# A change to a kernel

A Trainium2 kernel in raw Bass. Each change is traced through the code before it is run; then its result is given, and at the end why.

## The inputs

The reference program's inputs, by name, type and shape:

~~~text
L0_attn_x: float32 [16, 256, 128]
L0_attn_W_in: float32 [128, 256]
L0_attn_conv_x_w: float32 [4, 1, 128]
L0_attn_conv_x_b: float32 [128]
L0_attn_conv_z_w: float32 [4, 1, 128]
L0_attn_conv_z_b: float32 [128]
L0_attn_W_xdbl: float32 [128, 96]
L0_attn_W_dt: float32 [64, 128]
L0_attn_inv_dt: float32 [128]
L0_attn_D: float32 [128]
L0_attn_W_out: float32 [256, 128]
L0_attn_b_out: float32 [128]
L0_ffn_Wqkv: float32 [6, 128, 3072]
L0_ffn_q_scale: float32 [6, 64]
L0_ffn_k_scale: float32 [6, 64]
L0_ffn_Wo: float32 [6, 1024, 128]
L0_ffn_ln_g: float32 [6, 128]
L0_ffn_ln_b: float32 [6, 128]
L0_ffn_W1: float32 [6, 128, 682]
L0_ffn_b1: float32 [6, 682]
L0_ffn_W2: float32 [6, 341, 128]
L0_ffn_b2: float32 [6, 128]
~~~

## The kernel

This version passes the check below. Parts that the changes do not touch are left out, as marked.

~~~python
from contextlib import ExitStack
import numpy as np
import concourse.bass as bass
from concourse import mybir
ALU = mybir.AluOpType
ACT = mybir.ActivationFunctionType
AX_X = mybir.AxisListType.X
F32 = mybir.dt.float32
F32R = mybir.dt.float32r
P = 128
BATCH, SEQ, DIM = 16, 256, 128
TOKENS = BATCH * SEQ
GB = 2
GT = GB * SEQ
GROUPS = TOKENS // GT
TILES = TOKENS // P
DEPTH, HEADS, DH, WINDOW = 6, 16, 64, 32
INNER = HEADS * DH
PAIRS = HEADS // 2
FF = int(DIM * 4 * 2 / 3)
FCH = [(0, 128), (128, 128), (256, FF - 256)]
D_STATE, DT_RANK, D_CONV = 16, 64, 4
# ... lines 23 to 27 left out
UW = 2 * P + WINDOW
# ... lines 29 to 33 left out
AHEAD = 2
STATE_PE = {1: (0, 1), 2: (2, 3, 4), 5: (5,), 7: (6, 7), 9: ('xdbl',), 12: ('dt',)}
# ... lines 36 to 45 stand in the diff
QUADS = PAIRS // 2
KSLOT = 2
# ... lines 48 to 50 left out
CHUNKS = 8
# ... lines 52 to 67 left out
BACK = {"load": 10, "silu": 5, "mul": 8, "transpose": 9, "add": 9, "store": 12}
# ... lines 69 to 118 left out
def build(nc, x_in, W_in, W_xdbl, W_dt, W_out, mvec, Wqkv, Wo, W1, W2, lvec, tabs_c, mask_c, ident_c,
          headsum_c, conv_w, out):
    ctx = ExitStack()
    with ctx:
        def sb(name, shape, dt=F32):
            return ctx.enter_context(nc.sbuf_tensor(name, shape, dt))
        def seqs(ap):
            return ap.rearrange("p (b t) -> p b t", b=GB)
        def sem(name):
            return ctx.enter_context(nc.semaphore(name))
        xT = sb("xT", [P, TOKENS])
# ... lines 130 to 135 left out
        wv_h = sb("wv_h", [P, INNER], F32R)
        wv_l = sb("wv_l", [P, INNER], F32R)
        w1_h = sb("w1_h", [P, 2 * FF], F32R)
        w1_l = sb("w1_l", [P, 2 * FF], F32R)
# ... lines 140 to 142 left out
        xh = sb("xh", [P, 2, GB, SEQ], F32R)
        xl = sb("xl", [P, 2, GB, SEQ], F32R)
        ab = sb("ab", [P, 2, 2, GT])
        swp = sb("swp", [P, 2, GT])
        sm = sb("sm", [P, 2, 2, UW])
        pr = sb("pr", [P, 4, 2, 2, P + WINDOW])
        pt = sb("pt", [P, 4, 2, 2, P + WINDOW])
        xs2 = sb("xs2", [P, GT])
        rkb = sb("rkb", [P, KSLOT, GT])
        rkb_r = rkb[:, :, :].bitcast(F32R)
        xn_h = sb("xn_h", [P, GT], F32R)
        xn_l = sb("xn_l", [P, GT], F32R)
        gg = sb("gg", [P, 3, GT])
        xs = sb("xs", [P, GT])[:, :]
        xv, xn = gg[:, 0, :], gg[:, 1, :]
        tab = sb("tab", [P, 4, SEQ])
        ltab = sb("ltab", [P, 4, SEQ])
# ... lines 160 to 164 left out
        rsum = sb("rsum", [P, GT])
# ... lines 166 to 177 left out
        bank = [ctx.enter_context(nc.psum_tensor(f"bank{i}", [P, GT], F32)) for i in range(8)]
        k_dram = nc.dram_tensor("k_scratch", (2, 2, 4, GT), F32, kind="Internal").ap()
        c_dram = nc.dram_tensor("c_scratch", (2, D_STATE, GT), F32, kind="Internal").ap()
        s_dram = nc.dram_tensor("s_scratch", (P, TOKENS), F32, kind="Internal").ap()
        wide_f = wide[:, :, :].rearrange("p a n -> p (a n)")
        mx = bank[1][:, UW:UW + 4].rearrange("p (t i) -> p t i", t=2)
        pt_f, pr_f = (t[:, :, :, :, :].rearrange("p a b c d -> p (a b c d)") for t in (pt, pr))
# ... lines 185 to 198 stand in the diff
        u, z_act, delta, du = ([rot[:, i, :], rot[:, i + 1, :]] for i in (4, 6, 9, 11))
        xd, yy = rot[:, 8, :], rot[:, 13, :]
# ... lines 201 to 204 left out
        x_back = [raw[:, 0, :], raw[:, 1, :], ab[:, 0, 0, :], ab[:, 0, 1, :], ab[:, 1, 0, :], ab[:, 1, 1, :],
# ... lines 206 to 213 left out
        ln0_xT = sem("ln0_xT")
# ... lines 215 to 219 left out
        m_dA, m_dBu, m_scan, m_hC, m_acc, m_y, m_s, m_sout, m_sdma = (
            sem(f"m_{n}") for n in ("dA", "dBu", "scan", "hC", "acc", "y", "s", "sout", "sdma"))
        m_rl, m_du, m_w = (sem(f"m_{n}") for n in ("rl", "du", "w"))
# ... lines 223 to 227 left out
        x_hi, x_split = sem("x_hi"), sem("x_split")
# ... lines 229 to 239 left out
        xs_in, xs2_in = sem("xs_in"), sem("xs2_in")
        f_cen, f_xc, f_sq, f_var, f_ln, f_rstd, f_xn, f_gb, f_hi, f_split = (
            sem(f"f_{n}") for n in ("cen", "xc", "sq", "var", "ln", "rstd", "xn", "gb", "hi", "split"))
# ... lines 243 to 304 left out
        def chunk_views(c):
            if c in QK_CHUNKS:
                a = QK_CHUNKS.index(c)
                return (raw[:, c % 2, :].rearrange("p (r n) -> p r n", r=2), qk_chunk(wqk_h, a), qk_chunk(wqk_l, a))
            if c in V_CHUNKS:
                cols = slice(WC * V_CHUNKS.index(c), WC * V_CHUNKS.index(c) + WC)
                return raw[:, c % 2, :], wv_h[:, cols], wv_l[:, cols]
            cols = slice(FF * (c - 6), FF * (c - 6) + FF)
            return raw[:, c % 2, 0:FF], w1_h[:, cols], w1_l[:, cols]
        @block.sync
        def _(sp_e):
# ... lines 316 to 319 left out
            for dst, src in ((w_in, W_in),
                             (taps_c, conv_w[:, :].to_broadcast([P, D_CONV * 2 * P]).rearrange("p (k n) -> p k n", k=D_CONV)),
                             (ident[:, :], ident_c), (mv[:, :], mvec), (w_xdbl, W_xdbl), (w_dt[0:DT_RANK, :], W_dt)):
                sp_e.dma_start(dst, src).then_inc(consts_in, 16)
            load_x(1)
            for dst, src in ((w_out[:, :].rearrange("p (t c) -> p t c", t=2), W_out.rearrange("(t p) c -> p t c", p=P)),
                             (lv_all[:, :], lvec), (tab[:, :, :], tabs_c), (mask[:, :], mask_c),
                             (headsum[:, :, :], headsum_c)):
                sp_e.dma_start(dst, src).then_inc(later_in, 16)
            for g in range(2, GROUPS):
                load_x(g)
            def load_chunk(layer, c):
                done = layer * CHUNKS + c - 1
                if done > 0:
                    sp_e.wait_ge(w_lo, done)
                if c in QK_CHUNKS:
                    a = QK_CHUNKS.index(c)
                    for r in range(2):
                        cols = slice(INNER * r + 2 * P * a, INNER * r + 2 * P * a + 2 * P)
                        sp_e.dma_start(raw[:, c % 2, 2 * P * r:2 * P * r + 2 * P],
                                       Wqkv[bass.ds(layer, 1), :, cols].rearrange("l p n -> p (l n)"))\
                            .then_inc(raw_in[c % 2], 16)
                elif c in V_CHUNKS:
                    c0 = 2 * INNER + WC * V_CHUNKS.index(c)
                    sp_e.dma_start(raw[:, c % 2, :], Wqkv[bass.ds(layer, 1), :, c0:c0 + WC].rearrange("l p n -> p (l n)"))\
                        .then_inc(raw_in[c % 2], 16)
                else:
                    c0 = FF * (c - 6)
                    sp_e.dma_start(raw[:, c % 2, 0:FF], W1[bass.ds(layer, 1), :, c0:c0 + FF].rearrange("l p n -> p (l n)"))\
                        .then_inc(raw_in[c % 2], 16)
            def load_wo(layer):
                sp_e.dma_start(wo[:, :, :], Wo[bass.ds(layer, 1), :, :].rearrange("l (t p) c -> p (l t) c", p=P))\
                    .then_inc(wo_in, 16)
            def load_w2(layer):
                sp_e.dma_start(w2[:, 0:2, :], W2[bass.ds(layer, 1), 0:256, :].rearrange("l (t p) c -> p (l t) c", p=P))\
# ... lines 355 to 360 stand in the diff
                sp_e.dma_start(c_dram[g % 2, :, :], xd[DT_RANK + D_STATE:DT_RANK + 2 * D_STATE, :]).then_inc(c_kept, 16)
            def spread_C(n, g):
                if n == 0:
                    sp_e.wait_ge(c_kept, 16 * g + 16)
                after(sp_e, m_w, g, D_STATE, n + 1 - NC)
                sp_e.dma_start(cC[n % NC], c_dram[g % 2, n:n + 1, :].to_broadcast([P, GT])).then_inc(c_in[n % NC], 16)
            def store_s(g):
                sp_e.wait_ge(m_sout, g + 1)
                sp_e.dma_start(s_dram[:, g * GT:g * GT + GT], s_out).then_inc(m_sdma, 16)
            for c in range(2):
                load_chunk(0, c)
# ... lines 372 to 374 left out
            for g in range(GROUPS):
                for n in range(D_STATE):
# ... lines 377 to 391 stand in the diff
                    sp_e.dma_start(x_back[g].rearrange("p (t c) -> p t c", c=DIM), xv[:, 4 * g:4 * g + 4, :]).then_inc(s_in, 16)
                    sp_e.dma_start(sq[:, g, :], s_dram[:, g * GT:g * GT + GT]).then_inc(s_in, 16)
            def store(g):
                ov = out.rearrange("b (t p) c -> p (b t) c", p=P)
                sp_e.wait_ge(g_out, g + 1 + CREDIT)
# ... lines 397 to 402 stand in the diff
                    made = (n16 + (16 * q + j + 1))
                    sp_e.wait_ge(qk_mul, made)
                    for r in range(2):
                        sp_e.dma_start(swp[r:P:2, j % 2, :], ab[1 - r:P:2, j % 2, 1, :]).then_inc(swap_in[j % 2], 16)
# ... lines 407 to 414 left out
                def spread_k_norm(p, q):
# ... lines 416 to 421 left out
                    for i in range(2):
                        sp_e.dma_start(rkb[64 * i:64 * i + 64, p % KSLOT, :],
                                       k_dram[h, r, 2 * m + i:2 * m + i + 1, :].to_broadcast([64, GT]))\
                            .then_inc(kb_in[p % KSLOT], 16)
                def shift(q):
                    added = (n.n[1] + (q + 1))
                    src = seqs(xT[:, bass.ds(gs[1] * GT, GT)])
                    sp_e.wait_ge(at_add, added)
# ... lines 430 to 442 stand in the diff
                        shift_next(gs[2])
# ... lines 444 to 447 left out
                    if s == AT["k_out"][0] and nxt is not None:
                        keep_k_norms(0, nxt)
                    if s in SPREAD_STEPS and group_of(SPREAD_STEPS[s][0], o) is not None:
                        spread_k_norm(SPREAD_STEPS[s][1], group_of(SPREAD_STEPS[s][0], o))
                    if s in LOAD_AT.get(kind, ()):
                        load_chunk(nl, LOAD_AT[kind][s])
                    if kind == "last" and s == BACK["load"]:
                        load_back()
                    if kind == "drain" and s == BACK["store"]:
                        for g in range(GROUPS - 1):
                            store(g)
# ... lines 459 to 465 left out
            store(GROUPS - 1)
            sp_e.wait_ge(out_dma, 16 * GROUPS)
        @block.tensor
        def _(pe):
            def turn_x(g):
                after(pe, m_soft, g - 1, 1, 0)
                after(pe, m_rl, g - 1, 1, 0)
                if g > 0:
                    pe.wait_ge(ln0_xT, g)
                pe.wait_ge(ln0_xn, 4 * g + 4)
                for t in range(4):
                    mm = pe.transpose(bank[3][:, t * P:t * P + P], xtok[g][:, t, :], ident[:, :])
                mm.then_inc(ln0_tr, 1)
            def prelude(part, g, par):
                if isinstance(part, int):
                    src = seqs(xT[:, bass.ds(g * GT, GT)])
                    i, piece = part // 4, part % 4
                    k, lo, hi = ((1, 0, SEQ), (0, 1, SEQ), (2, 0, SEQ - 1), (3, 0, SEQ - 2))[piece]
                    if part == 0:
                        pe.wait_ge(ln0_xT, g + 1)
                    if piece == 0:
                        after(pe, m_silu, g, 2, i - 1)
                    mm = pe.matmul(seqs(bank[i][:, :])[:, :, lo:hi], w_conv[:, k, i * P:i * P + P],
                                   src[:, :, lo + k - 1:hi + k - 1], start=(piece == 0), stop=(piece == 3),
# ... lines 490 to 492 left out
                if part == "xdbl":
# ... lines 494 to 496 left out
                    pe.matmul(bank[2][0:96, :], w_xdbl, u[par], start=True, stop=True).then_inc(m_xdbl, 1)
                if part == "dt":
# ... lines 499 to 501 left out
                    pe.wait_ge(ln0_xT, min(g + 2, GROUPS))
# ... lines 503 to 511 left out
            def add_pair(k, g):
                after(pe, m_w, g, D_STATE, 2 * k + 2)
                if k not in SINGLE:
                    after(pe, m_hC, g, SUMS, summed(k + 1))
                if k == 0:
                    after(pe, m_y, g, 1, 0)
                parts = (2 * k, 2 * k + 1) if k in SINGLE else (2 * k + 1,)
                for n in parts:
                    mm = pe.matmul(bank[7][:, :], ident[:, :], hC[n % 4], start=(n in (0, 1) and n == parts[0]),
                                   stop=(n == D_STATE - 1))
                mm.then_inc(m_acc, 1)
            def state_out(g, par, more=True):
                after(pe, m_y, g, 1, 1)
                after(pe, m_xsplit, g, 1, 2 if more else 1)
                pe.matmul(bank[2][:, :], w_out[:, 0:P], yy, start=True, stop=False)
                pe.matmul(bank[2][:, :], w_out[:, P:2 * P], z_act[par], start=False, stop=True).then_inc(m_s, 1)
            def group(g, par, more):
# ... lines 529 to 533 left out
                for n in range(D_STATE):
                    if n + 2 < D_STATE:
                        spread_B(n + 2, g, par)
                    elif more:
                        spread_B(n + 2 - D_STATE, following, 1 - par)
                    if n >= 4 and n % 2 == 0:
                        add_pair(n // 2 - 2, g)
                    elif n in (0, 2) and g > 0:
                        add_pair(n // 2 + 6, before)
                    if n == STATE_AT["out"] and g > 0:
                        state_out(before, 1 - par)
# ... lines 545 to 555 left out
            for part in ("xdbl", "dt"):
                prelude(part, 0, 0)
# ... lines 558 to 567 stand in the diff
                pe.wait_ge(g_out, g - 1 + CREDIT)
                for t in range(4):
                    mm = pe.transpose(bank[g % 2][:, t * P:t * P + P], sq[:, g, t * P:t * P + P], ident[:, :])
# ... lines 571 to 579 stand in the diff
                              "var": (f_ln, n1, 1), "g": (f_gelu, n3, 3), "a": (f_h, n3, 3), "dn": (f_add, n1, 1)}
                    before = dict(zip(ROLES, (-3 if prev2 is not None else None, prev2, prev, cur)))
# ... lines 582 to 594 left out
                def project(j, q, bk):
                    if j == 0:
                        pe.wait_ge(x_split, n1 + (q + 1))
# ... lines 598 to 600 left out
                    three_pass(pe, bk[:, :], wqk_h[:, blk, :], wqk_l[:, blk, :],
                               xh[:, 1 - par, :, :].rearrange("p b t -> p (b t)"),
                               xl[:, 1 - par, :, :].rearrange("p b t -> p (b t)")).then_inc(qk_proj, 1)
                def make_v(s):
# ... lines 605 to 616 left out
                    for t in range(2):
                        mm = three_pass(pe, bank[3][:, t * VW:t * VW + VW], xh[:, xb, b, t * P:t * P + P],
                                        xl[:, xb, b, t * P:t * P + P], wv_h[:, cols], wv_l[:, cols])
                    mm.then_inc(v_proj, 1)
                def square_sums(k, q):
                    pe.wait_ge(qk_sq, n16 + (16 * q + 4 * k + 4))
                    for t in range(4):
                        mm = pe.matmul(bank[7][32 * t:32 * t + 32, :], headsum[:, k % 2, :],
# ... lines 625 to 681 left out
                def up(half, c, q, bk):
                    if half == 1 and c == 0:
# ... lines 684 to 687 left out
                    cols = slice(half * FF + c0, half * FF + c0 + cn)
                    three_pass(pe, bk[0:cn, :], w1_h[:, cols], w1_l[:, cols], xn_h[:, :], xn_l[:, :]).then_inc((f_a, f_g)[half], 1)
                def down(c, q):
                    cn = FCH[c][1]
                    if c == 0 and kind == "first":
# ... lines 693 to 697 left out
                def bank_work(s, whats):
                    k = sum(len(step) for step in BANK_STEPS[:s])
                    for b, (role, what, i, _) in enumerate(BANK_STEPS[s]):
# ... lines 701 to 713 left out
                        elif what in ("g", "a"):
                            up(("a", "g").index(what), i, q, bk)
                        elif what == "dn":
                            down(0, q)
# ... lines 718 to 723 stand in the diff
                    for role, c in due("down", s):
                        if c > 0 and group_of(role, o) is not None:
# ... lines 726 to 745 left out
            pe.wait_ge(w_lo, EARLY)
# ... lines 747 to 749 left out
        def _(act):
# ... lines 751 to 767 left out
            def x_store(g):
                act.wait_ge(ln0_tr, g + 1)
                act.activation(xT[:, g * GT:g * GT + GT], bank[3][:, :], ACT.Copy).then_inc(ln0_xT, 1)
# ... lines 771 to 779 left out
            def prelude(part, g, par):
                if part == "silu":
                    after(act, m_y, g, 1, -1)
                    after(act, m_s, g, 1, -1)
                    for i, o in enumerate((u[par], z_act[par])):
                        after(act, m_conv, g, 2, i + 1)
                        act.activation(o, bank[i][:, :], ACT.Silu, bias=mv[:, M_CXB + i:M_CXB + i + 1]).then_inc(m_silu, 1)
                    act.preload_act_table_set("natural_log_exp_and_others")
                if part == "xd":
# ... lines 789 to 791 left out
                    act.activation(xd[0:96, :], bank[2][0:96, :], ACT.Copy).then_inc(m_xd, 1)
                    act.activation(xd_h[par], bank[2][0:96, :], ACT.Copy).then_inc(m_xh, 1)
                if part == "soft":
                    after(act, m_dt, g, 1, 1)
                    after(act, m_delta, g, 1, 0)
                    act.activation(sp[0], bank[3][:, :], ACT.Abs, bias=mv[:, M_DT2:M_DT2 + 1]).then_inc(m_soft, 1)
# ... lines 798 to 801 left out
            def state_out(g):
                after(act, m_s, g, 1, 1)
                after(act, m_sdma, g, 16, 0)
                act.activation(s_out, bank[2][:, :], ACT.Identity, bias=mv[:, M_BO:M_BO + 1]).then_inc(m_sout, 1)
            def decay(n, g, par):
                if n == 0:
                    after(act, m_delta, g, 1, 1)
                after(act, m_scan, g, D_STATE, n - 3)
                act.activation(seqs(dA[n % 4])[:, :, 1:SEQ], seqs(delta[par])[:, :, 1:SEQ], ACT.Exp,
                               scale=-float(n + 1)).then_inc(m_dA, 1)
            def split_high(layer, c):
                total = 112 if c % 2 == 0 else 80
                due = {0: 32, 2: 64, 4: 96, 6: 112, 1: 32, 3: 48, 5: 64, 7: 80}[c]
                landed = total * layer + due
                act.wait_ge(raw_in[c % 2], landed)
                src, hi, _ = chunk_views(c)
                act.activation(hi, src, ACT.Copy).then_inc(w_hi, 1)
            def group(g, par, more):
                before = g - 1
                following = g + 1
                for n in range(D_STATE):
                    if n + AHEAD < D_STATE:
                        decay(n + AHEAD, g, par)
                    elif more:
# ... lines 826 to 831 stand in the diff
                        if n == LN_AT["rstd"]:
                            x_rstd(g + 2)
                        if n in (LN_AT["normal"], LN_AT["normal"] + 1):
                            x_normal(g + 2, ((0, 1), (2, 3))[n - LN_AT["normal"]])
                        if n == LN_AT["store"]:
                            x_store(g + 2)
# ... lines 838 to 845 stand in the diff
                prelude(part, 0, 0)
# ... lines 847 to 858 stand in the diff
                    act.wait_ge(qk_mul, n16 + (16 * q + j + 1))
                    if j % 4 == 0 and (cur is not None or j >= 8):
                        act.wait_ge(sq_part, n4 + (4 * q + j // 4 - 1))
                    act.activation(sq[:, j % NSQ, :], use_bank("qk", j)[:, :], ACT.Square).then_inc(qk_sq, 1)
                def probabilities(s):
# ... lines 864 to 868 left out
                    for i in range(2):
                        for t in range(2):
                            cs = slice(0, P) if t == 0 else slice(P, UW)
                            ins = act.activation(pr[:, s % 4, i, t, 0:P + WINDOW * t], sm[:, s % 2, i, cs], ACT.Exp,
# ... lines 873 to 875 left out
                def copy_outputs(p, q):
# ... lines 877 to 879 left out
                    act.activation(wide[:, p, :], bank[3][:, :], ACT.Copy).then_inc(o_sb, 1)
                def copy_v(i, q):
                    c, b = i // 2, i % 2
                    act.wait_ge(v_proj, n8 + (8 * q + i + 1))
                    act.activation(vtok[:, 2 * b:2 * b + 2, c * VW:c * VW + VW],
                                   bank[3][:, :].rearrange("p (t c) -> p t c", t=2), ACT.Copy).then_inc(v_sb, 1)
                def norms(h, q, ln):
# ... lines 887 to 894 left out
                        act.activation(rsum[:, :], rsum[:, :], ACT.Exp, scale=-0.5).then_inc(r_exp, 1)
                    if ln is not None:
# ... lines 897 to 903 stand in the diff
                    for c in range(3):
# ... lines 905 to 908 left out
                    act.preload_act_table_set("silu_and_others" if kind == "drain" else "natural_log_exp_and_others")
# ... lines 910 to 916 stand in the diff
                        copy_outputs(s // 2 - 3, cur)
                    if s in V_STEPS and group_of(V_STEPS[s][0], o) is not None:
                        copy_v(V_STEPS[s][1], group_of(V_STEPS[s][0], o))
                    if s in SPLIT_AT.get(kind, ()):
                        split_high(nl, SPLIT_AT[kind][s])
# ... lines 922 to 925 left out
                    if kind == "T2" and s == 1:
                        split_high(nl, 7)
                    if s == AT["centred"] and prev is not None:
                        act.wait_ge(f_cen, n1 + (prev + 1))
                        act.activation(xv, use_bank("cen", 0)[:, :], ACT.Square).then_inc(f_sq, 1)
                        act.activation(xn, use_bank("cen", 0)[:, :], ACT.Copy).then_inc(f_xc, 1)
                    if nxt is not None:
                        square(s, nxt)
# ... lines 934 to 936 left out
                    if s == AT["next_high"] and gs[2] is not None:
                        split_high_x(par)
                    if s == AT["ln_k"] and (nxt is not None or prev is not None):
                        norms(0, nxt, prev)
                    if s == AT["high"] and prev is not None:
                        act.wait_ge(f_gb, n1 + (prev + 1))
                        act.activation(xn_h[:, :], xn, ACT.Copy).then_inc(f_hi, 1)
                    if kind == "drain" and s == BACK["silu"]:
# ... lines 945 to 954 stand in the diff
        def _(pool):
            for i, c in enumerate(credited):
                pool.memset(credit[:, i:i + 1], 0.0).then_inc(c, CREDIT)
            def split_low(layer, c):
                made = layer * CHUNKS + c + 1
                pool.wait_ge(w_hi, made)
                src, hi, lo = chunk_views(c)
                pool.tensor_tensor(lo, src, hi.bitcast(F32), ALU.subtract).then_inc(w_lo, 1)
# ... lines 963 to 968 left out
            def weigh(n, g):
                after(pool, m_scan, g, D_STATE, n + 1)
                pool.wait_ge(c_in[n % NC], 16 * (g * D_STATE // NC + n // NC + 1))
# ... lines 972 to 976 left out
                if n % 2 and n // 2 not in SINGLE:
                    after(pool, m_w, g, D_STATE, n + 1)
                    pool.tensor_tensor(hC[n % 4], hC[n % 4], hC[n % 4 - 1], ALU.add).then_inc(m_hC, 1)
            def group(g, par, more):
                following = g + 1
                for n in range(D_STATE):
# ... lines 983 to 994 stand in the diff
                def normalise(e, q):
                    count = (n16 + (16 * q + e + 1))
                    pool.wait_ge(p_rden, count)
                    ins = pool.tensor_tensor(pr[:, e % 4, :, :, :], pr[:, e % 4, :, :, :],
                                             rden[:, e, :, :].rearrange("p t i -> p i t").unsqueeze(3)
                                             .to_broadcast([P, 2, 2, P + WINDOW]), ALU.mult)
                    ins.then_inc(p_norm, 1)
                def rotate(j, q):
                    pool.wait_ge(swap_in[j % 2], z256 + (256 * q + 32 * (j // 2) + 32))
                    pool.wait_ge(qk_mul, n16 + (16 * q + j + 1))
                    pool.tensor_tensor(rot[:, PAIRS * (j % 2) + j // 2, :], ab[:, j % 2, 0, :], swp[:, j % 2, :],
# ... lines 1006 to 1022 left out
                def split_low_x(buf):
                    made = (n1 + 3 if cur is not None else n1 + 2)
                    pool.wait_ge(x_hi, made)
                    pool.tensor_tensor(xl[:, buf, :, :], seqs(xs2[:, :]), xh[:, buf, :, :].bitcast(F32), ALU.subtract)\
                        .then_inc(x_split, 1)
                def low(q):
# ... lines 1029 to 1034 stand in the diff
                        normalise(s - 2, cur)
                    if s < 2 and cur is not None:
                        rotate(s + 14, cur)
                    if s >= 2 and nxt is not None:
                        rotate(s - 2, nxt)
                    if s - 1 in SPLIT_AT.get(kind, ()):
                        split_low(nl, SPLIT_AT[kind][s - 1])
                    if kind == "T2" and s in (1, 2):
                        split_low(nl, 5 + s)
# ... lines 1044 to 1046 left out
                    if s == AT["next_low"] and gs[2] is not None:
                        split_low_x(par)
                    if prev is not None:
                        if s == AT["norm"]:
# ... lines 1051 to 1058 stand in the diff
        def _(dve):
            chain = [0]
            def linked(ins):
                chain[0] += 1
                ins.then_inc(link["dve"], 1)
                dve.wait_ge(link["dve"], chain[0])
# ... lines 1065 to 1070 stand in the diff
                dve.tensor_reduce(st[g][:, 0, :], xtok[g], AX_X, ALU.add).then_inc(ln0_sum, 1)
                dve.wait_ge(ln0_sum, g + 1)
# ... lines 1073 to 1081 left out
            dve.tensor_scalar(center_w[:, :], ident[:, :], 1.0 / DIM, None, ALU.subtract)
# ... lines 1083 to 1085 left out
            for t, count in picks:
                ins = dve.tensor_copy(t[0:96, 0:count * P].rearrange("p (n c) -> p n c", c=P),
                                      ident[0:96, n:n + count].unsqueeze(2).to_broadcast([96, count, P]))
                n += count
            ins.then_inc(consts_made, 1)
            dve.wait_ge(consts_made, 1)
            for i in range(4):
                dve.memset(seqs(dA[i])[:, :, 0:1], 0.0)
            def prelude(part, g, par):
                if part == "xlow":
                    after(dve, m_xh, g, 1, 1)
                    dve.tensor_tensor(xd_l[par], bank[2][0:96, :], xd_h[par].bitcast(F32), ALU.subtract)\
                        .then_inc(m_xsplit, 1)
                if part == "relu":
                    after(dve, m_dt, g, 1, 1)
                    after(dve, m_soft, g, 1, 1)
                    dve.tensor_scalar(delta[par], bank[3][:, :], mv[:, M_DT2:M_DT2 + 1], 0.0, ALU.add, ALU.max)\
                        .then_inc(m_rl, 1)
            def skip(g, par):
                after(dve, m_acc, g, NPAIR, NPAIR)
                after(dve, m_s, g, 1, 0)
                dve.scalar_tensor_tensor(yy, u[par], mv[:, M_D:M_D + 1], bank[7][:, :], ALU.mult, ALU.add).then_inc(m_y, 1)
            def group(g, par, more):
                before = g - 1
                following = g + 1
                for n in range(D_STATE):
                    grown = bank[4 + (g * D_STATE + n) % 3][:, :]
                    after(dve, m_B, g, D_STATE, n + 1)
# ... lines 1114 to 1116 left out
                    after(dve, m_dA, g, D_STATE, n + 1)
                    after(dve, m_w, g, D_STATE, n + 1 - NH)
                    after(dve, m_dBu, g, D_STATE, n + 1)
                    dve.tensor_tensor_scan(hst[n % NH], dA[n % 4], grown, 0.0,
                                           ALU.mult, ALU.add).then_inc(m_scan, 1)
                    if n == STATE_AT["skip"] and g > 0:
                        skip(before, 1 - par)
# ... lines 1124 to 1129 left out
                            prelude(part, following, 1 - par)
            for n in sorted(STATE_DVE):
# ... lines 1132 to 1138 stand in the diff
                base = layer * 4 + 2 * part
                dve.tensor_copy(lvq[:, part:part + 1], lv_all[:, bass.ds(layer * NVEC + (V_QS + part), 1)]).then_inc(lvq_ok, 1)
# ... lines 1141 to 1145 left out
                made = (base + 2)
                dve.wait_ge(lvq_ok, made)
# ... lines 1148 to 1165 stand in the diff
                dve.tensor_tensor(sq[:, g, :], xT[:, g * GT:g * GT + GT], sq[:, g, :], ALU.mult).then_inc(g_mul, 1)
            def add_back(g):
                dve.wait_ge(g_T, g + 1 + CREDIT)
# ... lines 1169 to 1174 stand in the diff
                def products(j, q):
                    dve.wait_ge(qk_proj, n16 + (16 * q + j + 1))
                    if cur is not None or j >= 2:
                        dve.wait_ge(qk_rot, n16 + (16 * q + j - 1))
                    for i in range(2):
                        ins = dve.tensor_tensor(seqs(ab[:, j % 2, i, :]), seqs(use_bank("qk", j)[:, :]),
                                                ltab[:, 2 * (j % 2) + i:2 * (j % 2) + i + 1, :]
                                                .to_broadcast([P, GB, SEQ]), ALU.mult)
                    ins.then_inc(qk_mul, 1)
                def scale_q(h, q):
                    dve.wait_ge(rq_T, n2 + (2 * q + h + 1))
                    src = use_bank("rqT", h)[:, :].rearrange("p (t r c) -> p t r c", t=4, r=2)[:, :, :, 0:4]
                    up = KUP * QK_SCALE
                    dve.tensor_scalar(rq[:, h, :, :, :], src, up, None, ALU.mult)
                    dve.tensor_scalar(nrq[:, h, :, :, :], src, -up, None, ALU.mult).then_inc(rq_sb, 1)
                def residual(q):
                    dve.wait_ge(at_out, n4 + (4 * q + 4))
                    dst = xT[:, bass.ds(gs[1] * GT, GT)]
                    dve.tensor_tensor(dst, dst, use_bank("wo", 0)[:, :], ALU.add).then_inc(at_add, 1)
                def residual2(q):
                    dve.wait_ge(f_dn, n1 + (q + 1))
                    dst = xT[:, bass.ds(gs[0] * GT, GT)]
# ... lines 1197 to 1201 left out
                def copy_probs(e, q):
# ... lines 1203 to 1205 left out
                    dve.transpose(pt[96:128, e % 4, :, 0, P:P + WINDOW], pr[0:32, e % 4, :, 1, 0:WINDOW])
                    dve.tensor_copy(pt[:, e % 4, :, :, 0:P],
                                    bank[2][:, :].rearrange("p (i t c) -> p i t c", i=2, t=2)).then_inc(p_Tsb, 1)
                def maxima(s):
# ... lines 1210 to 1214 left out
                    for i in range(2):
                        for t in range(2):
                            cs = slice(0, P) if t == 0 else slice(P, UW)
                            ins = dve.tensor_tensor_reduce(sm[:, s % 2, i, cs], bank[i][:, cs], mask[:, cs],
# ... lines 1219 to 1224 left out
                def clamp(h, q):
# ... lines 1226 to 1229 left out
                    dve.tensor_scalar(rsum[:, :], bank[7][:, :], 1e-24, None, ALU.max).then_inc(sq_clamp, 1)
                def gated(c, q):
                    cn = FCH[c][1]
                    dve.wait_ge(f_a, n3 + (3 * q + c + 1))
                    dve.wait_ge(f_gelu, n3 + (3 * q + c + 1))
# ... lines 1235 to 1240 stand in the diff
                        denominators(s - 2, cur)
                    if s < 4 and prev is not None:
# ... lines 1243 to 1251 left out
                    if s >= 1 and nxt is not None:
                        products(s - 1, nxt)
# ... lines 1254 to 1257 left out
                    if s == AT["scale_q"][0] and nxt is not None:
                        scale_q(0, nxt)
# ... lines 1260 to 1264 left out
                    if s == AT["clamp"][0] and nxt is not None:
                        clamp(0, nxt)
# ... lines 1267 to 1274 left out
                        for g in range(GROUPS - 1):
                            gate_state(g, 1 if g < 4 else 2)
# ... lines 1277 to 1295 stand in the diff
def constants():
    half = np.arange(0, DH, 2, dtype=np.float32)
    inv_freq = (np.float32(1.0) / np.float32(10000.0) ** (half / np.float32(DH))).astype(np.float32)
    t = np.arange(SEQ, dtype=np.float32)
    freqs = t[:, None] * inv_freq[None, :]
    base = (half + np.float32(0.4 * DH)) / np.float32(1.4 * DH)
    power = (t - SEQ // 2) / np.float32(WINDOW // 2)
# ... lines 1303 to 1312 left out
    wide = np.arange(P + WINDOW)[None, :] - WINDOW
    def band(k):
        return np.where((k > q) | (k < q - WINDOW), MASKED, 0.0)
# ... lines 1316 to 1355 left out
~~~

## The check

Each version is built for the chip and then run in the instruction-level simulator with its race detector on. The run must end, and the outputs must be finite and agree with the reference within bounds. A version can fail by a data race, a semaphore race, a deadlock, NaN or inf, wrong values, a read of memory that it has not written, or a refusal by the build. The simulator fills memory that was never written with NaN and refuses most reads of bytes that still belong to an earlier tile.

## Change 1, to the kernel above

~~~diff
--- before.py
+++ after.py
@@ -36,10 +36,12 @@
 STATE_ACT = {8: ('silu',), 10: ('xd',), 13: ('soft',)}
 STATE_DVE = {11: ('xlow',), 13: ('relu',)}
 LN_AT = {'square': 0, 'rstd': 5, 'normal': 5, 'sum': 0, 'shift': 4, 'turn': 8, 'store': 11}
-EARLY_AT = {10: 2, 12: 3, 14: 4, 17: 5, 19: 6}
+TAIL = {"pairs": 1, "out": 3, "skip": 2, "out_sb": 4, "store": 6, "split": (3, 6)}
+EARLY_AT = {10: 2, 12: 3, 14: 4, 17: 5, 19: 6, 26: 7}
 SP_AT = {"state": 14}
 STATE_AT = {'skip': 3, 'out': 4, 'out_sb': 6, 'delta': 13}
-EARLY = 5
+EARLY = 6
+SPLIT_AT_STEP = {1: 0, 3: 1, 5: 2, 7: 3, 9: 4, 22: 5}
 CREDIT = 1
 NH = 4
 VW = INNER // 4
@@ -185,14 +187,15 @@
         xtok = [(pt_f if g < 4 else pr_f)[:, g % 4 * GT:g % 4 * GT + GT].rearrange("p (t c) -> p t c", c=DIM)
                 for g in range(GROUPS)]
         xsq = vtok[:, 0, 0:DIM]
-        picks = [(w1_h[:, :], 5), (w1_l[:, :], 5), (wv_h[:, INNER // 2:], 4), (wv_l[:, INNER // 2:], 2)]
+        picks = [(w1_h[:, :], 5), (w1_l[:, :], 5), (xh[:, 1, :, :].rearrange("p b t -> p (b t)"), 4),
+                 (xl[:, 1, :, :].rearrange("p b t -> p (b t)"), 2)]
         pick_B = [t[0:96, i * P:i * P + P] for t, count in picks for i in range(count)]
         xd_h = (rkb_r[0:96, 0, :], xn_h[0:96, :])
         xd_l = (rkb_r[0:96, 1, :], xn_l[0:96, :])
         w_in = ab[:, 0, 0, 0:2 * P]
         w_xdbl = ab[:, 0, 1, 0:DT_RANK + 2 * D_STATE]
         w_dt = ab[:, 1, 0, 0:P]
-        w_out = ab[:, 1, 1, 0:2 * P]
+        w_out = pt_f[:, 4 * GT:4 * GT + 2 * P]
         taps_c = ltab[:, :, :]
         w_conv = sm[:, :, :, :].rearrange("p a b c -> p (a b c)")[:, 0:D_CONV * 2 * P].rearrange("p (k n) -> p k n", k=D_CONV)
         cC = [rot[:, i, :] for i in range(4)] + [sq[:, 4 + i, :] for i in range(4)]
@@ -355,6 +358,10 @@
                     .then_inc(w2_in, 16)
                 sp_e.dma_start(w2[0:FCH[2][1], 2:3, :], W2[bass.ds(layer, 1), 256:FF, :].rearrange("l p c -> p l c"))\
                     .then_inc(w2_in, 16)
+            def shift_x(x):
+                src = seqs(xT[:, x * GT:x * GT + GT])
+                sp_e.dma_start(seqs(xs2[:, :])[0:64], src[0:64]).then_inc(xs2_in, 16)
+                sp_e.dma_start(seqs(xs2[:, :])[64:128, :, 1:SEQ], src[64:128, :, 0:SEQ - 1]).then_inc(xs2_in, 16)
             def keep_C(g):
                 after(sp_e, m_w, g, D_STATE, -D_STATE)
                 sp_e.wait_ge(m_xd, g + 1)
@@ -377,15 +384,15 @@
                     spread_C(n, g)
                     if g * D_STATE + n in EARLY_AT:
                         load_chunk(0, EARLY_AT[g * D_STATE + n])
+                    if g == GROUPS - 1 and n == 10:
+                        sp_e.wait_ge(ln0_xT, 1)
+                        shift_x(0)
                     if n == SP_AT["state"] and g > 0:
                         store_s(g - 1)
                 if g + 1 < GROUPS:
                     keep_C(g + 1)
-            store_s(GROUPS - 1)
-            sp_e.wait_ge(m_sdma, 16 * GROUPS)
-            for c in range(EARLY + 2, CHUNKS):
-                load_chunk(0, c)
             def load_back():
+                sp_e.wait_ge(m_sdma, 16 * GROUPS)
                 sp_e.wait_ge(sq_part, 4 * ITEMS + CREDIT)
                 sp_e.wait_ge(qk_rot, 16 * ITEMS + CREDIT)
                 for g in range(GROUPS):
@@ -397,6 +404,7 @@
                 sp_e.dma_start(ov[:, 4 * g:4 * g + 4, :], x_back[g].rearrange("p (t c) -> p t c", c=DIM)).then_inc(out_dma, 16)
             def turn(n, o, par, gs, kind, l):
                 prev2, prev, cur, nxt = o
+                first = nxt is not None and cur is None
                 nk, n2, n8, n16 = n.z[64], n.n[2], n.n[8], n.n[16]
                 nl = l + 1
                 def swap(j, q):
@@ -430,13 +438,11 @@
                     sp_e.dma_start(seqs(xs)[0:64], src[0:64]).then_inc(xs_in, 16)
                     sp_e.dma_start(seqs(xs)[64:128, :, 1:SEQ], src[64:128, :, 0:SEQ - 1]).then_inc(xs_in, 16)
                 def shift_next(x):
-                    done = (n.n[1] + 2) if cur is not None else None
-                    src = seqs(xT[:, bass.ds(x * GT, GT)])
-                    if done is not None:
-                        sp_e.wait_ge(x_split, done)
-                    sp_e.dma_start(seqs(xs2[:, :])[0:64], src[0:64]).then_inc(xs2_in, 16)
-                    sp_e.dma_start(seqs(xs2[:, :])[64:128, :, 1:SEQ], src[64:128, :, 0:SEQ - 1]).then_inc(xs2_in, 16)
+                    sp_e.wait_ge(x_split, n.n[1] + (2 if cur is not None else 1))
+                    shift_x(x)
                 for s in range(16):
+                    if first and s == TAIL["store"]:
+                        store_s(GROUPS - 1)
                     if nxt is not None:
                         swap(s, nxt)
                     if s == AT["next_shift"] and gs[2] is not None:
@@ -558,10 +564,7 @@
             pe.wait_ge(consts_made, 1)
             pe.wait_ge(later_in, 16 * NLATER)
             state_groups(pe, group)
-            for k in (6, 7):
-                add_pair(k, GROUPS - 1)
-            state_out(GROUPS - 1, 1, False)
-            pe.wait_ge(m_sout, GROUPS)
+            pe.wait_ge(m_scan, D_STATE * GROUPS)
             def turn_back(g):
                 pe.wait_ge(sc_bias, 16 * ITEMS + CREDIT)
                 pe.wait_ge(g_mul, g + 1 + CREDIT)
@@ -571,9 +574,11 @@
                 mm.then_inc(g_T, 1)
             def turn(n, o, par, gs, kind, l):
                 prev2, prev, cur, nxt = o
+                first = nxt is not None and cur is None
                 n1, n2, n3, n4, n8, n16 = (n.n[k] for k in (1, 2, 3, 4, 8, 16))
                 if prev is None and cur is not None:
                     pe.wait_ge(w_lo, CHUNKS)
+                    pe.wait_ge(m_sout, GROUPS)
                 chunk0 = ((l + 1) * CHUNKS) if kind in ("T0", "T1", "T2") else None
                 def free_bank(k):
                     reader = {"qk": (qk_sq, n16, 16), "rqT": (rq_sb, n2, 2), "wo": (at_add, n1, 1), "cen": (f_xc, n1, 1), "sum": (sq_clamp, n2, 2),
@@ -718,6 +723,11 @@
                         elif what == "sum":
                             square_sums(2 * i, q)
                 for s in range(16):
+                    if first and s == TAIL["pairs"]:
+                        for k in (6, 7):
+                            add_pair(k, GROUPS - 1)
+                    if first and s == TAIL["out"]:
+                        state_out(GROUPS - 1, 1, False)
                     if cur is not None:
                         scores(s)
                     bank_work(s, ("dn", "wo", "rqT", "cen"))
@@ -826,6 +836,9 @@
                         decay(n + AHEAD - D_STATE, following, 1 - par)
                     if n == STATE_AT["out_sb"] and g > 0:
                         state_out(before)
+                    if g == GROUPS - 1 and n == 8:
+                        act.wait_ge(xs2_in, 32)
+                        act.activation(xh[:, 0, :, :], seqs(xs2[:, :]), ACT.Copy).then_inc(x_hi, 1)
                     if g + 2 < GROUPS:
                         if n in (LN_AT["square"], LN_AT["square"] + 1):
                             x_squares(g + 2, ((0, 1), (2, 3))[n - LN_AT["square"]])
@@ -838,8 +851,8 @@
                     if more:
                         for part in STATE_ACT.get(n, ()):
                             prelude(part, following, 1 - par)
-                    if g == 0 and n % 2 == 1 and n // 2 < EARLY:
-                        split_high(0, n // 2)
+                    if g * D_STATE + n in SPLIT_AT_STEP:
+                        split_high(0, SPLIT_AT_STEP[g * D_STATE + n])
             prelude("silu", 0, 0)
             x_store(1)
             for part in ("xd", "soft"):
@@ -847,12 +860,12 @@
             for n in range(AHEAD):
                 decay(n, 0, 0)
             state_groups(act, group)
-            state_out(GROUPS - 1)
             def silu(a, b):
                 act.wait_ge(f_add, ITEMS - GROUPS + b + CREDIT)
                 act.activation(xT[:, a * GT:b * GT], xT[:, a * GT:b * GT], ACT.Silu).then_inc(g_silu, 1)
             def turn(n, o, par, gs, kind, l):
                 prev2, prev, cur, nxt = o
+                first = nxt is not None and cur is None
                 n1, n2, n3, n4, n8, n16 = (n.n[k] for k in (1, 2, 3, 4, 8, 16))
                 nl = (l + 1) if kind in ("load", "T0", "T2") else None
                 def square(j, q):
@@ -897,7 +910,7 @@
                         act.wait_ge(f_ln, n1 + (ln + 1))
                         act.activation(xv, xv, ACT.Exp, scale=-0.5).then_inc(f_rstd, 1)
                 def split_high_x(buf):
-                    landed = (n.z[32] + 64 if cur is not None else n.z[32] + 32)
+                    landed = n.z[32] + (96 if cur is not None else 64)
                     act.wait_ge(xs2_in, landed)
                     act.activation(xh[:, buf, :, :], seqs(xs2[:, :]), ACT.Copy).then_inc(x_hi, 1)
                 def gelu(q):
@@ -910,7 +923,13 @@
                 if kind == "T2":
                     act.wait_ge(f_a, n3 - 3)
                     split_high(nl, 6)
+                if prev is None and cur is not None:
+                    act.wait_ge(m_sdma, 16 * GROUPS)
                 for s in range(16):
+                    if first and s == TAIL["out_sb"]:
+                        state_out(GROUPS - 1)
+                    if first and s in TAIL["split"]:
+                        split_high(0, EARLY + TAIL["split"].index(s))
                     if s % 2 == 0 and s < 6 and prev is not None:
                         copy_outputs(s // 2 + 5, prev)
                     if s % 2 == 0 and s >= 6 and cur is not None:
@@ -945,10 +964,7 @@
                         silu(0, 4)
                         silu(4, GROUPS - 1)
                         act.preload_act_table_set("natural_log_exp_and_others")
-            act.preload_act_table_set("natural_log_exp_and_others")
             act.wait_ge(m_B, D_STATE * GROUPS)
-            for c in range(EARLY, CHUNKS):
-                split_high(0, c)
             flow(act, turn, (1, 2, 3, 4, 8, 16), (32,))
             silu(GROUPS - 1, GROUPS)
         @block.gpsimd
@@ -983,12 +999,17 @@
                     weigh(n, g)
                     if more and n == STATE_AT["delta"]:
                         prelude(following, 1 - par)
-                    if g == 0 and n % 2 == 1 and n // 2 < EARLY:
-                        split_low(0, n // 2)
+                    if g * D_STATE + n in SPLIT_AT_STEP:
+                        split_low(0, SPLIT_AT_STEP[g * D_STATE + n])
+                    if g == GROUPS - 1 and n == 10:
+                        pool.wait_ge(x_hi, CREDIT + 1)
+                        pool.tensor_tensor(xl[:, 0, :, :], seqs(xs2[:, :]), xh[:, 0, :, :].bitcast(F32), ALU.subtract)\
+                            .then_inc(x_split, 1)
             prelude(0, 0)
             state_groups(pool, group)
             def turn(n, o, par, gs, kind, l):
                 prev2, prev, cur, nxt = o
+                first = nxt is not None and cur is None
                 n1, n2, n8, n16 = (n.n[k] for k in (1, 2, 8, 16))
                 z128, z256 = n.z[128], n.z[256]
                 nl = (l + 1) if kind in ("load", "T0", "T2") else None
@@ -1029,6 +1050,8 @@
                     pool.wait_ge(f_hi, n1 + (q + 1))
                     pool.tensor_tensor(xn_l[:, :], xn, xn_h[:, :].bitcast(F32), ALU.subtract).then_inc(f_split, 1)
                 for s in range(16):
+                    if first and s in TAIL["split"]:
+                        split_low(0, EARLY + TAIL["split"].index(s))
                     if s < 2 and prev is not None:
                         normalise(s + 14, prev)
                     if s >= 2 and cur is not None:
@@ -1051,8 +1074,6 @@
                             normed(prev)
                         if s == AT["low"]:
                             low(prev)
-            for c in range(EARLY, CHUNKS):
-                split_low(0, c)
             pool.wait_ge(lv_ok, 1)
             flow(pool, turn, (1, 2, 8, 16), (128, 256))
         @block.vector
@@ -1065,6 +1086,8 @@
             dve.memset(mean_w[:, :], 1.0 / DIM)
             dve.memset(eps[:, :], 1e-5)
             dve.memset(seqs(xs)[64:128, :, 0:1], 0.0)
+            dve.memset(xh[64:128, 0, :, 0:1].bitcast(F32), 0.0)
+            dve.memset(xl[64:128, 0, :, 0:1].bitcast(F32), 0.0)
             dve.memset(xs2[64:128, :].rearrange("p (b t) -> p b t", b=GB)[:, :, 0:1], 0.0)
             def x_sum(g):
                 dve.wait_ge(x_tok[g], 16)
@@ -1132,7 +1155,6 @@
                 for part in STATE_DVE[n]:
                     prelude(part, 0, 0)
             state_groups(dve, group)
-            skip(GROUPS - 1, 1)
             dve.wait_ge(later_in, 16 * NLATER)
             dve.wait_ge(ln0_xT, GROUPS)
             def layer_tables(layer, part):
@@ -1148,18 +1170,6 @@
             def layer_vectors(layer):
                 dve.tensor_copy(lv[:, :], lv_all[:, bass.ds(layer * NVEC, NVEC)]).then_inc(lv_ok, 1)
                 dve.wait_ge(lv_ok, layer + 1)
-            def split_high_x(g, buf):
-                src = seqs(xT[:, bass.ds(g * GT, GT)])
-                dve.tensor_copy(xh[0:64, buf, :, :], src[0:64])
-                dve.tensor_copy(xh[64:128, buf, :, 1:SEQ], src[64:128, :, 0:SEQ - 1]).then_inc(x_hi, 1)
-            def split_low_x(g, buf, count, half):
-                src = seqs(xT[:, bass.ds(g * GT, GT)])
-                if half == 0:
-                    dve.wait_ge(x_hi, count)
-                    dve.tensor_tensor(xl[0:64, buf, :, :], src[0:64], xh[0:64, buf, :, :].bitcast(F32), ALU.subtract)
-                else:
-                    dve.tensor_tensor(xl[64:128, buf, :, 1:SEQ], src[64:128, :, 0:SEQ - 1],
-                                      xh[64:128, buf, :, 1:SEQ].bitcast(F32), ALU.subtract).then_inc(x_split, 1)
             def gate_state(g, count):
                 dve.wait_ge(g_silu, count)
                 dve.wait_ge(s_in, 32 * GROUPS)
@@ -1169,6 +1179,7 @@
                 dve.tensor_tensor(x_back[g], x_back[g], bank[g % 2][:, :], ALU.add).then_inc(g_out, 1)
             def turn(n, o, par, gs, kind, l):
                 prev2, prev, cur, nxt = o
+                first = nxt is not None and cur is None
                 n1, n2, n3, n4, n8, n16 = (n.n[k] for k in (1, 2, 3, 4, 8, 16))
                 nk = n.z[64]
                 nl = (l + 1) if kind in ("load", "T0", "T2") else None
@@ -1235,6 +1246,16 @@
                     dve.scalar_tensor_tensor(gg[0:cn, c, :], use_bank("a", c)[0:cn, :], lv[0:cn, V_B1A + c:V_B1A + c + 1],
                                              gg[0:cn, c, :], ALU.add, ALU.mult).then_inc(f_h, 1)
                 for s in range(16):
+                    if first and s == TAIL["skip"]:
+                        skip(GROUPS - 1, 1)
+                    if first and s == 7:
+                        dve.wait_ge(m_sout, GROUPS)
+                        dve.memset(xh[64:128, 1, :, 0:1].bitcast(F32), 0.0)
+                        dve.memset(xl[64:128, 1, :, 0:1].bitcast(F32), 0.0)
+                        dve.memset(pr[:, :, :, 0, P:P + WINDOW], 0.0)
+                        dve.memset(pt[:, :, :, 0, P:P + WINDOW], 0.0)
+                    if first and s in (4, 5):
+                        dve.memset(bank[s - 4][:, :], 0.0)
                     if s < 2 and prev is not None:
                         denominators(s + 14, prev)
                     if s >= 2 and cur is not None:
@@ -1277,19 +1298,9 @@
                     if kind == "drain" and s == BACK["add"]:
                         for g in range(GROUPS - 1):
                             add_back(g)
-            dve.memset(xh[64:128, :, :, 0:1].bitcast(F32), 0.0)
-            dve.memset(xl[64:128, :, :, 0:1].bitcast(F32), 0.0)
-            split_high_x(0, 0)
-            for half in range(2):
-                split_low_x(0, 0, CREDIT + 1, half)
             for part in range(2):
                 layer_tables(0, part)
             layer_vectors(0)
-            dve.wait_ge(m_sout, GROUPS)
-            dve.memset(pr[:, :, :, 0, P:P + WINDOW], 0.0)
-            dve.memset(pt[:, :, :, 0, P:P + WINDOW], 0.0)
-            for i in range(2):
-                dve.memset(bank[i][:, :], 0.0)
             flow(dve, turn, (1, 2, 3, 4, 8, 16), (64,))
             gate_state(GROUPS - 1, 3)
             add_back(GROUPS - 1)
~~~

### Trace

**Step 1. The diff in order.**
- Constants: `TAIL`, `EARLY_AT[26]=7`, `EARLY=6`, `SPLIT_AT_STEP` with chunk 5 at step 22.
- `picks`: its last two entries move from `wv_h`/`wv_l` to buffer 1 of `xh`/`xl`. `w_out` moves from `ab[1,1]` to `pt_f[2048:2304]`.
- SP: `shift_x`; x0 shifted at g=7, n=10; tail store and late loads removed; `m_sdma` wait moved into `load_back`; `shift_next` waits rewritten; `store_s(7)` at s=6.
- PE: tail pairs at s=1, `state_out` at s=3; `m_scan` wait before the flow, `m_sout` wait in turn 2.
- ACT: x0 high half at g=7, n=8; chunk splits rescheduled; `landed` raised by 32; state output at s=4; `m_sdma` wait in turn 2; a table preload removed.
- Pool: x0 low half at g=7, n=10; chunks 6 and 7 at s=3 and 6.
- DVE: buffer-0 memsets early; skip at s=2; bank 0/1 memsets at s=4 and 5; remaining memsets at s=7; old x splitters removed.

**Step 2. Chunk pipeline.** The `due` table gives two DMAs each to chunks 0, 1, 2 and 4, and one each to 3, 5, 6 and 7.
- Chunk 5 loads at step 17 after `w_lo` reaches 4 (chunk 3, step 7). ACT at step 22 wants `raw_in[1] >= 64`, which is 32+16+16.
- Chunk 6 loads at step 19 after `w_lo >= 5` (chunk 4, step 9).
- Chunk 7 loads at step 26 after `w_lo >= 6`, met by Pool's split at step 22. It reuses `raw[:,1]` only after chunk 5 is read.
- Chunks 6 and 7 want 112 and 80, the full totals. `EARLY + index` gives 6 and 7.

The engines' orders agree; no cycle appears.

**Step 3. Does any early chunk destroy a selector?** Chunk 5 writes `wv_h[:,512:1024]`, where a pick used to be, so the move is needed. The new homes hold 4*128 = 512 columns in `xh[:,1]` and 256 of 512 in `xl[:,1]`. The count is 5+5+4+2 = 16. Chunks 6 and 7 overwrite the w1 picks, but ACT keeps `act.wait_ge(m_B, D_STATE * GROUPS)` before the flow. Pool's `w1_l` write follows `w_hi`. The x0 split writes buffer 0 only. Selectors are safe.

**Step 4. `w_out` in `pt_f`.** `pt` has 4*2*2*160 = 2560 columns; `xtok` uses 0 to 2047 and `w_out` ends at 2304. The first-turn `products` now write `ab[:,1,1]`, which no longer holds the weight. `pt[...,P:]` is cleared at DVE s=7 after `m_sout >= 8`; ACT's output waited on `m_s`, after PE's last read of `w_out`. Left-out aliases at lines 201 to 204 are not visible.

**Step 5. x0 split counts.** SP raises `xs2_in` to 32. ACT at n=8 waits 32 and makes `x_hi` = CREDIT+1 = 2, and Pool waits 2. Can SP be blocked by ACT's wait? SP at n=10 needs `m_w` through state 2 of group 7; ACT has already issued decays through n=10. No cycle. `x_split` becomes 2, PE's `n1+(q+1)` for q=0. The first `shift_next` waits `n1+1` = 2, so both readers of `xs2` have finished. Its DMAs bring `xs2_in` to 64, matching `n.z[32]+64`; the next turn waits 96. The unchanged `n1+2` in Pool's split matches the second `x_hi`. Column 0 of partitions 64 to 127 of `xs2` is zeroed at the start, before the scans that ACT transitively waits on.

**Step 6. Tail order.**
- PE s=1 runs pairs 6 and 7.
- DVE s=2 skip waits on `m_acc`.
- PE s=3 waits on `m_y`.
- ACT s=4 waits on `m_s` and `m_sdma >= 112`, given by `store_s(6)` at g=7, n=14.
- SP s=6 waits `m_sout >= 8`.
- ACT turn 2 waits `m_sdma >= 128`, already issued by SP in turn 1.

DVE s=1 needs only `qk_proj` 1, which PE can produce without skip. The chain is acyclic.

**Step 7. Banks.** The projections may reuse banks 4 to 6; `pe.wait_ge(m_scan, 128)` covers the scans that read them. Bank 3's readers precede delta and those scans. Bank 7 holds the state sum; PE's `state_out` at s=3 waits on `m_y`, so PE's later writes to the bank, `square_sums(0)` among them, come after skip's read. Bank 2's next printed reader is `copy_probs`, first run for `cur` in turn 2, and turn 2 waits `m_sout`. Banks 0 and 1 last held group 7's convolution, read by ACT before `xd`, hence before the scans. `scores` needs `cur`, so turn 2 is the next writer, after products later than the s=5 memset. The Trainium skill's PSUM page says engines may not meet in one bank and quadrant; each printed handover has a semaphore.

**Step 8. `rot` under the tail.** `u[1]` is rot 5, `yy` is rot 13, `z_act[1]` is rot 7. Pool writes rot 5 at j=10 and rot 13 at j=11. The first waits `qk_mul` 11, after skip in DVE order. The second waits on product 11, fed by a projection after PE's `state_out`. Rot 7 belongs to j=14, in turn 2. rot 0 to 3 held C rows; Pool itself read them, and its rotate waits `qk_mul` from DVE, whose last scan had waited on `m_w` past those reads. Rot 8's DMA reader completed through `c_kept`.

**Step 9. The s=7 memset of `xh[64:128,1,:,0:1]`.** ACT's `split_high_x(par)` writes the same column in the same turn, with par=1 since PE projects from `1 - par` = 0. Are they ordered? ACT's squares wait for `qk_mul` j+1, and DVE emits products(s-1) after its step-7 memsets, so an ACT split after square 6 or later is ordered. Pool rotates j=s-2 first, so from s=8 its split is ordered. `AT["next_high"]` and `AT["next_low"]` are left out, and no printed line shows an early value.

**Step 10. `hC` and `sq`.** PE reads `hC` at s=1, while ACT's Square 0 could follow project 0 alone. Squares 1 onward follow product 1, after skip's `m_acc` wait. Whether `hC` shares `sq[:,0]` is in left-out lines, so only that one slot stays open.

**Step 11. Removed waits and tables.** `load_back` regains `m_sdma`. ACT's removed preload followed the one ending `prelude("silu")`, which names the same set. DVE's early table work touches `ltab` and `lvq`, not tail state. The new memsets are fp32 bitcasts as before; Pool's subtraction has SBUF operands only.

**Step 12. Weighing.** Counts, credits and tail handovers agree. The riskiest new access is the s=7 clearing of `xh`/`xl` buffer 1 beside the same turn's split, closed for a late split by `act.wait_ge(qk_mul, n16 + (16 * q + j + 1))`. A hidden alias could give a data race. The forecast is a pass.

Verdict before the run: it passes the check (chance of passing: 72 in 100).

### Result

The version passed the check. It also gave the right result on a Trainium2 chip.

## Why change 1 passed

A near version failed with a data race:

~~~text
RaceCondition: Serialization hazard (Pool instruction with Q7 core 4 reading SBUF partitions 64-79 then Pool instruction with Q7 core 0 reading SBUF partitions 64-79): the earlier instruction is Pool instruction #223 and engine Pool is only synchronized with Pool instructions through #221 when the current instruction issues; two Q7 cores both reading, or both writing, the same 16 SBUF partitions at the same time can corrupt data and hang the Pool engine (seen on trn2 hardware). Make the Pool engine wait for the earlier instruction's completion before it issues the current one.
Earlier instruction:
[cut]
~~~

From that version to this one (the hunks that bear on the fault; 8 others are left out):

~~~diff
--- before.py
+++ after.py
@@ -358,4 +359,8 @@
                 sp_e.dma_start(w2[0:FCH[2][1], 2:3, :], W2[bass.ds(layer, 1), 256:FF, :].rearrange("l p c -> p l c"))\
                     .then_inc(w2_in, 16)
+            def shift_x(x):
+                src = seqs(xT[:, x * GT:x * GT + GT])
+                sp_e.dma_start(seqs(xs2[:, :])[0:64], src[0:64]).then_inc(xs2_in, 16)
+                sp_e.dma_start(seqs(xs2[:, :])[64:128, :, 1:SEQ], src[64:128, :, 0:SEQ - 1]).then_inc(xs2_in, 16)
             def keep_C(g):
                 after(sp_e, m_w, g, D_STATE, -D_STATE)
@@ -380,4 +385,7 @@
                     if g * D_STATE + n in EARLY_AT:
                         load_chunk(0, EARLY_AT[g * D_STATE + n])
+                    if g == GROUPS - 1 and n == 10:
+                        sp_e.wait_ge(ln0_xT, 1)
+                        shift_x(0)
                     if n == SP_AT["state"] and g > 0:
                         store_s(g - 1)
@@ -832,7 +837,7 @@
                     if n == STATE_AT["out_sb"] and g > 0:
                         state_out(before)
-                    if g == GROUPS - 1 and n == 2:
-                        act.activation(xh[0:64, 0, :, :], seqs(xT[:, 0:GT])[0:64], ACT.Copy)
-                        act.activation(xh[64:128, 0, :, 1:SEQ], seqs(xT[:, 0:GT])[64:128, :, 0:SEQ - 1], ACT.Copy).then_inc(x_hi, 1)
+                    if g == GROUPS - 1 and n == 8:
+                        act.wait_ge(xs2_in, 32)
+                        act.activation(xh[:, 0, :, :], seqs(xs2[:, :]), ACT.Copy).then_inc(x_hi, 1)
                     if g + 2 < GROUPS:
                         if n in (LN_AT["square"], LN_AT["square"] + 1):
@@ -995,12 +1000,10 @@
                     if more and n == STATE_AT["delta"]:
                         prelude(following, 1 - par)
-                    if g == 0 and n % 2 == 1 and n // 2 < EARLY:
-                        split_low(0, n // 2)
-                    if g == GROUPS - 1 and n == 4:
+                    if g * D_STATE + n in SPLIT_AT_STEP:
+                        split_low(0, SPLIT_AT_STEP[g * D_STATE + n])
+                    if g == GROUPS - 1 and n == 10:
                         pool.wait_ge(x_hi, CREDIT + 1)
-                        pool.tensor_tensor(xl[0:64, 0, :, :], seqs(xT[:, 0:GT])[0:64], xh[0:64, 0, :, :].bitcast(F32), ALU.subtract)
-                    if g == GROUPS - 1 and n == 6:
-                        pool.tensor_tensor(xl[64:128, 0, :, 1:SEQ], seqs(xT[:, 0:GT])[64:128, :, 0:SEQ - 1],
-                                           xh[64:128, 0, :, 1:SEQ].bitcast(F32), ALU.subtract).then_inc(x_split, 1)
+                        pool.tensor_tensor(xl[:, 0, :, :], seqs(xs2[:, :]), xh[:, 0, :, :].bitcast(F32), ALU.subtract)\
+                            .then_inc(x_split, 1)
             prelude(0, 0)
             state_groups(pool, group)
~~~

The fragile place is the x0 low half on Pool at `g == GROUPS - 1`. The shift by one token treats partitions 0 to 63 and 64 to 127 differently. The near version did that in Pool itself, with `xl[64:128, 0, :, 1:SEQ]` at `n == 6`. Pool counts its Q7 cores from the operand's start partition, so core 0 of that instruction reads partitions 64-79. An instruction starting at partition 0 reads them with core 4. The message names exactly this pair of cores and says Pool was synchronised only through #221 when #223 was the earlier instruction. Likely #223 is an instruction of `weigh(6, g)`, issued just before; the message does not name it.

This version lets two DMAs, `shift_x(0)`, fill `xs2`: partitions 0 to 63 unshifted, and partitions 64 to 127 shifted by one token. Pool then runs one `pool.tensor_tensor(xl[:, 0, :, :], seqs(xs2[:, :]), xh[:, 0, :, :].bitcast(F32), ALU.subtract)`. Every operand starts at partition 0, so each core keeps the same 16 partitions as in its neighbours. The data are ordered by `act.wait_ge(xs2_in, 32)` and `pool.wait_ge(x_hi, CREDIT + 1)`.

The deciding rule, that two Q7 cores must not both read the same 16 partitions unsynchronised, comes from the message, which reports corruption and hangs on trn2.

The trace in hindsight. The forecast was right. Steps 5 to 8 carried it: the `xs2_in` counts 32, 64 and 96, `x_split` at 2, the tail order and the rot slots 5, 13 and 7 all recount correctly. The gap is Pool: step 11 checked only that the subtraction "has SBUF operands only" and never compared start partitions with neighbouring Pool instructions, the risk the near version met. Steps 4, 9 and 10 left doubts on left-out lines: aliases, `AT["next_high"]` and `AT["next_low"]`, and `sq[:,0]` against `hC`. The checker found no race there in this build, and the chip run gave right results.

To carry over. When a Pool instruction is added or split by partition halves, compare the start partition of each operand with those of the neighbouring Pool instructions: a read that starts at 64 after a read that starts at 0 and covers all 128 partitions, or a write after such a write, puts two Q7 cores on the same 16 partitions, so Pool needs a wait or an explicit drain between them.
